# A change to a kernel

A Trainium2 kernel in raw Bass. Each change is traced through the code before it is run; then its result is given, and at the end why.

## The inputs

From the reference program:

~~~python
kernel_name = 'mk_gnn_ffn_d1_gnn_r8_eb9bb8'
~~~

The reference program's inputs, by name, type and shape:

~~~text
x: float32 [6250, 256]
src: int32 [100000]
dst: int32 [100000]
edge_weight: float32 [100000]
L0_gnn_Wq1: float32 [256, 256]
L0_gnn_bq1: float32 [256]
L0_gnn_Wk1: float32 [256, 256]
L0_gnn_bk1: float32 [256]
L0_gnn_Wv1: float32 [256, 256]
L0_gnn_bv1: float32 [256]
L0_gnn_We1: float32 [1, 256]
L0_gnn_Wskip1: float32 [256, 256]
L0_gnn_bskip1: float32 [256]
L0_gnn_Wbeta1: float32 [768, 1]
L0_gnn_Wq2: float32 [256, 256]
L0_gnn_bq2: float32 [256]
L0_gnn_Wk2: float32 [256, 256]
L0_gnn_bk2: float32 [256]
L0_gnn_Wv2: float32 [256, 256]
L0_gnn_bv2: float32 [256]
L0_gnn_We2: float32 [1, 256]
L0_gnn_Wskip2: float32 [256, 256]
L0_gnn_bskip2: float32 [256]
L0_gnn_Wbeta2: float32 [768, 1]
L0_ffn_gate_w: float32 [256, 8]
L0_ffn_gate_b: float32 [8]
L0_ffn_w1: float32 [8, 256, 1024]
L0_ffn_b1: float32 [8, 1024]
L0_ffn_w2: float32 [8, 1024, 256]
L0_ffn_b2: float32 [8, 256]
~~~

## The kernel

This version passes the check below. Parts that the changes do not touch are left out, as marked.

~~~python
from contextlib import ExitStack
import numpy as np
import concourse.bass as bass
from concourse import mybir
F32 = mybir.dt.float32
I32 = mybir.dt.int32
ALU = mybir.AluOpType
ACT = mybir.ActivationFunctionType
AX = mybir.AxisListType.X
ds = bass.ds
P = 128
NODES, EDGES, D, HEADS = 6250, 100000, 256, 8
HD = D // HEADS
LAYERS = 3
J = 4
SE = P * J
SUPER = -(-EDGES // SE)
NBLK = 50
REAL_BLK = -(-NODES // P)
NPAD = NBLK * P
U = 5
# ... lines 22 to 28 left out
AW = HD + 2
# ... lines 30 to 34 left out
FAR = 1 << 20
START = 1
EXPERTS, FF = 8, 1024
CAP = max(1, -(-5 * NODES // (4 * EXPERTS)))
# ... lines 39 to 44 stand in the diff
        self.eng, self.sem, self.per, self.start, self.base, self.n = eng, sem, per, start, start, 0
    def at(self, iteration, done=0):
        self.base, self.n = iteration * self.per + self.start, done
    def inc(self, ins):
        self.n += 1
        ins.then_inc(self.sem, 1)
    def wait(self):
        self.eng.wait_ge(self.sem, self.base + self.n)
# ... lines 53 to 58 left out
def build(nc, a, out):
    dram = lambda name, shape, dt=F32: nc.dram_tensor(name, shape, dt, kind="Internal").ap()
# ... lines 61 to 66 left out
    xn_dram = dram("xn_dram", (NPAD, D))
    slots_dram = dram("slots_dram", (EXPERTS * CAPP, D))
    y_dram = dram("y_dram", (EXPERTS * 2 * HALF, D))
    with ExitStack() as ctx:
# ... lines 71 to 76 left out
        psQ = pb("psQ", [P, 4, 512])
        psG = pb("psG", [P, 512])
        psA = pb("psA", [P, 512])
        psT = pb("psT", [P, 512])
# ... lines 81 to 85 left out
        ident = sb("ident", [P, P])
# ... lines 87 to 99 left out
        accT = sb("acc", [P, NBLK * HEADS * AW])
        acc = accT[:, :].rearrange("p (b h w) -> p b h w", b=NBLK, h=HEADS)
        accF = accT[:, :].rearrange("p (b w) -> p b w", b=NBLK)
        RING = 2 * U * J * 2 * D
# ... lines 104 to 143 left out
        def view(at, *shape, of=ringT, room=RING, dt=None):
            n = int(np.prod(shape))
            assert at + n <= room, (at, n)
            names = " ".join(f"d{i}" for i in range(len(shape)))
            flat = of[:, at:at + n]
            if dt is not None:
                flat = flat.bitcast(dt)
            if len(shape) == 1:
                return flat, at + n
            return flat.rearrange(f"p ({names}) -> p {names}",
                                  **{f"d{i}": x for i, x in enumerate(shape)}), at + n
# ... lines 155 to 173 left out
        EU = 5
        ACCN = NBLK * HEADS * AW
        o = 0
        wcat, o = view(o, 2, 4 * D)
# ... lines 178 to 181 left out
        hT, o = view(o, 2, 2, P)
# ... lines 183 to 190 left out
        ly, o2 = view(o2, EU, 2, D)
        lh, o2 = view(o2, EU, 2, D)
        GW = 2 * U * J * P
        GT = G[:, :, :, :, :].rearrange("p r i j n -> p (r i j n)")
        xr, o = view(0, EU, 2, D, of=GT, room=GW)
        hin, o = view(o, EU, 2, D, of=GT, room=GW)
# ... lines 197 to 208 left out
        hb_in = [sem(f"hb_in_{i}") for i in range(2)]
        pst = [sem(f"proj_stored_{i}") for i in range(EU)]
        PAIRS = NBLK // 2
        LOOPS = PAIRS // EU
# ... lines 213 to 238 left out
        def rounds(eng, n, body):
            body(0, True)
            with eng.Fori(1, n) as m:
                body(m, False)
        def block_of(eng, x):
            return x and eng.value_load(blkI[0:1, ds(x.k, 1)], min_val=0, max_val=NBLK - 1)
        ZERO_DMAS = 4
        ZW = EXPERTS * CAPP * D // (P * ZERO_DMAS)
        zeros = accT[:, 10 * SLOTS:10 * SLOTS + ZW]
        split = lambda x: x.rearrange("p n (h d) -> p n h d", h=HEADS)
        pair_rows = lambda dram_rows, it: dram_rows[ds(it * 2 * P, 2 * P), :].rearrange("(n p) d -> p n d", n=2)
        STORED = LOOPS * 32
        flat3 = lambda x: x.rearrange("p b e -> p (b e)")
        def held(eng):
            eng.sem_inc(s["held"], 1)
# ... lines 254 to 260 stand in the diff
        cum, o = view(o, NBLK, EXPERTS, of=accT, room=ACCN)
        tot, o = view(o, NBLK, EXPERTS, of=accT, room=ACCN)
        run, o = view(o, NBLK, EXPERTS, of=accT, room=ACCN)
        mx, o = view(o, NBLK, of=accT, room=ACCN)
        se, o = view(o, NBLK, of=accT, room=ACCN)
        ms, o = view(o, NBLK, of=accT, room=ACCN)
        pos, o = view(o, NBLK, of=accT, room=ACCN)
        base, o = view(o, NBLK, of=accT, room=ACCN)
        kept, o = view(o, NBLK, of=accT, room=ACCN)
        wgt, o = view(o, NBLK, of=accT, room=ACCN)
# ... lines 271 to 278 stand in the diff
        w1, o = view(o, 2, 2, FF)
        w2, o = view(o, 2, FF // P, D)
        xs, o = view(o, 2, CT, D)
# ... lines 282 to 289 stand in the diff
        fo, o = view(o, EU, D)
        fin, o = view(o, D)
        nn, o = view(o, D)
        ty, o = view(o, D)
        cl, o = view(o, D)
        idx5 = sb("idx5", [P, 2 * EU], I32)
        w_ex = [sem(f"w_ex_{i}") for i in range(2)]
        xs_in = [sem(f"xs_in_{i}") for i in range(2)]
        sc_in = [sem(f"sc_in_{i}") for i in range(EU)]
        sc_done = [sem(f"sc_done_{i}") for i in range(EU)]
        yg_in = [sem(f"yg_in_{i}") for i in range(EU)]
        x2_in = [sem(f"x2_in_{i}") for i in range(EU)]
# ... lines 302 to 317 stand in the diff
                        sp.wait_ge(sc_done[r], m * 16)
                    sp.dma_start(xsc[:, r, :], xn_dram[ds((m * EU + r) * P, P), :]).then_inc(sc_in[r], 16)
# ... lines 320 to 339 stand in the diff
                    sp.wait_ge(s["fo_done"], m * EU + r + 1)
                    sp.dma_start(x2b[:, r, :], x2_dram[ds((m * EU + r) * P, P), :]).then_inc(x2_in[r], 16)
        def moe_pool(pool):
            with pool.Fori(0, LOOPS) as m:
                for r in range(EU):
                    pool.wait_ge(s["h_ready"], m * EU + (LAYERS * PAIRS + r + 1 + EU))
                    for dst, src in ((xn_dram, ly), (x2_dram, lh)):
                        pool.dma_start(pair_rows(dst, m * EU + r), src[:, r, :, :]).then_inc(h_st[r], 16)
            pool.wait_ge(s["slots_ready"], 1)
            def scatter(m, first):
                for r in range(EU):
                    if not first:
                        pool.wait_ge(sc_done[r], m * 16)
                        held(pool)
                    pool.tensor_copy(idx5[:, r:r + 1], slotw[:, ds(m * EU + r, 1)]).then_inc(s["sidx"], 1)
# ... lines 355 to 361 left out
            with pool.Fori(0, EXPERTS // 2) as m:
                for r in range(2):
                    pool.wait_ge(s["y_ev"], m * (2 * CT) + (r * CT + CT + 2))
                    full = 2 * HALF // P
                    rest = 2 * HALF - full * P
                    pool.dma_start(y_dram[ds(m * (4 * HALF) + r * 2 * HALF, full * P), :]
                                   .rearrange("(t p) d -> p t d", p=P), yb[:, 0:full, :]).then_inc(s["y_st"], 16)
                    pool.dma_start(y_dram[ds(m * (4 * HALF) + (r * 2 * HALF + full * P), rest), :],
                                   yb[0:rest, full, :]).then_inc(s["y_st"], 16)
            pool.wait_ge(s["y_st"], EXPERTS * 32)
            with pool.Fori(0, SROUNDS) as m:
                for r in range(EU):
                    pool.wait_ge(s["fo_done"], m * EU + r + 1)
                    held(pool)
                    pool.tensor_copy(idx5[:, EU + r:EU + r + 1], slotr[:, ds(m * EU + r, 1)]).then_inc(s["gidx"], 1)
                    pool.wait_ge(s["gidx"], m * EU + r + 1)
                    held(pool)
                    pool.indirect_dma_start(yg[:, r, :], None, y_dram,
# ... lines 380 to 408 stand in the diff
                    act.dma_start(out[ds((m * EU + r) * P, P), :], fo[:, r, :]).then_inc(o_st[r], 16)
# ... lines 410 to 470 stand in the diff
            e8_bc = e8[:, :].unsqueeze(1).to_broadcast([P, NBLK, EXPERTS])
            c.link(dve.tensor_reduce(mx, lg, AX, ALU.max))
            c.link(dve.tensor_tensor(eq, lg, per_token(mx), ALU.subtract))
# ... lines 474 to 483 left out
            for e in range(EXPERTS):
                last = dve.tensor_tensor_scan(run[:, :, e], ones[:, 0:NBLK], psB[:, e:NGATE:EXPERTS], 0.0,
# ... lines 486 to 503 left out
            def add_bias(m, first):
                for r in range(2):
                    dve.wait_ge(w_ex[r], m * (5 * 16) + 5 * 16)
                    if r or not first:
                        dve.wait_ge(s["y_st"], m * 64 + r * 32)
                    for t in range(CT):
                        n = min(P, 2 * HALF - t * P)
                        bank = (psA, psT)[t % 2]
                        dve.wait_ge(s["y_mm"], m * (2 * CT) + (r * CT + t + 1 + 2 * CT))
                        dve.tensor_tensor(yb[0:n, t, :], bank[0:n, 0:D], b2b[0:n, r, :], ALU.add
                                          ).then_inc(s["y_ev"], 1)
# ... lines 515 to 535 left out
        def _(sp):
            sp.dma_start(lastI[0:KH, :], a["last"].to_broadcast([KH, SUPER - 1])).then_inc(s["last_in"], 16)
# ... lines 538 to 556 left out
            def turn(phase):
                for c in range(2):
                    sp.dma_start(wcat[:, c, :], a["wcat"][ds(phase * D + c * P, P), :]).then_inc(s["w_in"], 16)
                sp.dma_start(bias_bc[:, :], a["bcat"][ds(phase, 1), :].to_broadcast([P, 4 * D])
                             ).then_inc(s["w_in"], 16)
                sp.dma_start(we_next[:, :], a["we"][ds(phase, 1), :].to_broadcast([P, D])).then_inc(s["w_in"], 16)
            def rows_of(phase, source):
                with sp.Fori(0, LOOPS) as m:
                    for r in range(EU):
                        sp.wait_ge(s["h_ready"], phase * PAIRS + m * EU + r + 1)
                        sp.dma_start(xr[:, r, :, :], pair_rows(source, m * EU + r)).then_inc(xr_in[r], 16)
            def epilogue_weights(l):
                sp.dma_start(we_bc[:, :], a["we"][ds(l, 1), :].to_broadcast([P, D])).then_inc(s["e_in"], 16)
# ... lines 570 to 572 left out
            def edges(l):
# ... lines 574 to 576 left out
                def body(step, batch):
                    an = batch(0)
                    if an is None:
                        return
                    steps = [step(i) for i in range(U)]
                    blocks = [sp.value_load(blkI[0:1, ds(x.k, 1)], min_val=0, max_val=NBLK - 1) for x in steps]
                    for x, b in zip(steps, blocks):
                        sp.wait_ge(s["q_ready"], (x.n + 1) * 2)
                        sp.dma_start(qring[:, x.i, :], qx_dram[ds(b * P, P), D:QX]).then_inc(q_in[x.i], 16)
                    sp.wait_ge(s["scanned"], an.g + START)
                    sp.dma_start(res[:, :], res_dram[ds(steps[0].k * HEADS, PB), :]).then_inc(s["res_in"], 16)
                edge_loop(sp, l, body)
                sp.wait_ge(s["acc_done"], (l + 1) * STEPS + START)
                held(sp)
            sp.wait_ge(s["setup_done"], 1)
            turn(0)
            rows_of(0, a["x"])
            with sp.Fori(0, LAYERS - 1) as l:
                edges(l)
                epilogue_weights(l)
                turn(l + 1)
# ... lines 598 to 603 stand in the diff
                    sp.dma_start(xr[:, r, :, :], pair_rows(qx_dram[:, 0:D], m * EU + r)).then_inc(xr_in[r], 16)
                    sp.dma_start(lx[:, r, :, :], pair_rows(a["x"], m * EU + r)).then_inc(x_in[r], 16)
            moe_sync(sp)
        @block.gpsimd
        def _(pool):
            for name, n in (("q_ready", 2 * U), ("agg_done", RS), ("g_used", RS), ("v_used", RS), ("k_used", 2), ("et_done", 2),
                            ("w_dve", RS), ("w_act", RS), ("scaled", RS), ("tr_done", 2 * EU), ("hT_done", 2),
                            ("mm_done", 2), ("ev_done", 2), ("h_ready", EU), ("y_mm", 2 * CT),
                            ("y_ev", 2), ("fo_done", EU)):
                pool.sem_inc(s[name], n)
            for name in ("scanned", "pb_done", "alpha_ready", "acc_done", "oh_done", "chain_B", "act_B",
                         "h_cp"):
                pool.sem_inc(s[name], START)
# ... lines 617 to 637 left out
            def turn(phase):
                with pool.Fori(0, LOOPS) as m:
                    for r in range(EU):
                        pool.wait_ge(s["pout"], phase * PAIRS + m * EU + r + 1)
                        pool.dma_start(pair_rows(kv_dram, m * EU + r), kvb[:, r, :, :]).then_inc(pst[r], 16)
                        pool.dma_start(pair_rows(qx_dram, m * EU + r), qxb[:, r, :, :]).then_inc(pst[r], 16)
            def edges(l):
                pool.memset(accT[:, :], 0.0).then_inc(s["acc_zero"], 1)
# ... lines 646 to 648 left out
                def body(step, batch):
                    an = batch(0)
                    if an is None:
                        return
                    for i in range(U):
                        x = step(i)
                        pool.wait_ge(s["v_used"], x.n + 1)
                        if i == 0:
                            held(pool)
                            pool.tensor_copy(idxb[:, an.r, :, :], srcI[:, ds(x.k, U), :]).then_inc(s["idx_done"], 1)
                            pool.wait_ge(s["idx_done"], an.g + 1)
                        held(pool)
                        for j in range(J):
                            pool.indirect_dma_start(
                                kv[:, an.r, i, j, :], None, kv_dram,
                                bass.IndirectOffsetOnAxis(ap=idxb[:, an.r, i, j:j + 1], axis=0)
                            ).then_inc(kv_in[an.r][i], 16)
# ... lines 666 to 668 left out
            turn(0)
            with pool.Fori(0, LAYERS - 1) as l:
                edges(l)
                turn(l + 1)
            edges(LAYERS - 1)
            moe_pool(pool)
        @block.scalar
        def _(act):
            def deviations(it):
                act.wait_ge(s["ln_var"], it + 1)
                act.activation(sd[:, :], ve[:, :], ACT.Sqrt).then_inc(s["ln_sd"], 1)
            def mixing(it):
                act.wait_ge(s["z_ready"], it + 1)
                act.activation(ez[:, :], zc[:, :], ACT.Exp, scale=-1.0).then_inc(s["z_exp"], 1)
# ... lines 683 to 689 stand in the diff
                            act.wait_ge(s["mm_done"], gi + 1)
                            act.activation(hT[:, n, :, :].rearrange("p c t -> p (c t)"), (psG, psT)[n][:, 0:D],
                                           ACT.Copy).then_inc(s["hT_done"], 1)
            def edges(l):
                def build_G(x):
                    act.wait_ge(s["g_used"], x.n + 1)
                    for j in range(J):
                        act.activation(G[:, x.r, x.i, j, :], iota_r[:, :], ACT.Abs,
                                       bias=ndl[:, ds(x.k, 1), j]).then_inc(s["g_abs"], 1)
                def finish_G(x):
                    act.wait_ge(s["g_abs"], (x.n + 1) * J)
                    flat = G[:, x.r, x.i, :, :].rearrange("p j n -> p (j n)")
                    act.activation(flat, flat, ACT.Relu, bias=1.0, scale=-1.0).then_inc(s["g_ready"], 1)
# ... lines 703 to 707 left out
                def edge_term(x):
                    act.wait_ge(s["alpha_ready"], x.n + START)
# ... lines 710 to 715 left out
                def exponentials(bn):
                    act.wait_ge(s["chain_B"], bn.g * KB + 10 + START)
                    act.wait_ge(s["pb_done"], bn.g + START)
                    act.activation(pT[:, :], Dm[:, :], ACT.Exp, scale=SCALE).then_inc(s["act_B"], 1)
                    act.wait_ge(s["chain_B"], bn.g * KB + 11 + START)
                    act.activation(gx[:, :], gd[:, :], ACT.Exp, scale=SCALE).then_inc(s["act_B"], 1)
                def copy_weights(bn):
                    act.wait_ge(s["pb_done"], bn.g + 1 + START)
                    for name in ("w_dve", "w_act", "scaled"):
                        act.wait_ge(s[name], bn.g * U - U + RS)
                    act.activation(pB[:, bn.r, :, :, :].rearrange("p j s h -> p (j s h)"),
                                   psB[:, 128:128 + J * PB], ACT.Copy).then_inc(s["act_B"], 1)
                    act.activation(fB[:, bn.r, :, :].rearrange("p s h -> p (s h)"), psB[:, 64:64 + PB], ACT.Copy,
                                   bias=1.0).then_inc(s["act_B"], 1)
                def weight_column(x):
                    act.wait_ge(s["act_B"], x.batch.g * KACT + 3 + START)
                    act.wait_ge(s["g_used"], x.n - 1 + RS)
                    act.activation(W[:, x.half, :, :, HD], pB[:, x.r, :, x.i, :], ACT.Copy).then_inc(s["w_act"], 1)
                def keep_sums(x, b):
# ... lines 735 to 737 left out
                    act.activation(here, psA[:, 0:HEADS * AW], ACT.Copy).then_inc(s["acc_done"], 1)
                def body(step, batch):
                    for i in range(U):
                        b = block_of(act, step(i - LAG - 1))
                        if step(i + 1):
                            copy_OH(step(i + 1))
                        if i == 1 and batch(-1):
                            exponentials(batch(-1))
                        if step(i):
                            edge_term(step(i))
                        if step(i - LAG):
                            weight_column(step(i - LAG))
                        if step(i + 2):
                            build_G(step(i + 2))
                        if step(i - LAG - 1):
                            keep_sums(step(i - LAG - 1), b)
                        if step(i + 2):
                            finish_G(step(i + 2))
                        if i == 1 and batch(-1):
# ... lines 757 to 771 stand in the diff
            pe.wait_ge(s["steps_ready"], 1)
            for g in range(2):
                for i, arr in enumerate((srcF, dloc, ewF)):
                    bank = (psQ[:, 0, :], psQ[:, 1, :], psQ[:, 2, :], psQ[:, 3, :], psG[:, :], psA[:, :])[3 * g + i]
                    for j in range(J):
# ... lines 777 to 785 stand in the diff
                        pe.wait_ge(s["h_ready"], it + 1 + EU)
                        for n in range(2):
# ... lines 788 to 803 stand in the diff
                    pe.wait_ge(s["g_ready"], x.n + 1)
                    pe.wait_ge(s["oh_done"], x.n + START)
                    for j in range(J):
                        last = pe.transpose(psG[:, j * P:(j + 1) * P], G[:, x.r, x.i, j, :], ident[:, :])
                    last.then_inc(s["gt_done"], 1)
                def expand_q(x):
                    pe.wait_ge(s["oh_done"], x.n + 1 + START)
                    pe.wait_ge(q_in[x.i], (x.batch.g + 1) * 16)
                    for jj in range(2):
                        pe.wait_ge(s["et_done"], x.n * 2 + jj + 1)
                        for j in (2 * jj, 2 * jj + 1):
                            last = pe.matmul(psQ[:, j, 0:QW], OH[:, x.half, j, :], qring[:, x.i, :],
                                             start=True, stop=True)
                        last.then_inc(s["q_ready"], 1)
                def turn_scores(bn):
                    pe.wait_ge(s["alpha_ready"], (bn.g + 1) * U + START)
                    pe.wait_ge(s["chain_B"], bn.g * KB + START)
# ... lines 821 to 825 left out
                def maxima_up(bn):
                    pe.wait_ge(s["act_B"], bn.g * KACT + START)
                    pe.wait_ge(s["chain_B"], bn.g * KB + 2 + START)
# ... lines 829 to 831 left out
                def maxima_down(bn):
                    pe.wait_ge(s["chain_B"], bn.g * KB + 5 + START)
# ... lines 834 to 836 left out
                def turn_weights(bn):
                    pe.wait_ge(s["chain_B"], bn.g * KB + KB + START)
                    held(pe)
                    pe.matmul(psB[:, 64:64 + PB], crossOH[:, :], gm[:, :], start=True, stop=True)
                    pe.wait_ge(s["act_B"], bn.g * KACT + 1 + START)
# ... lines 842 to 846 left out
                def add_up(x):
                    pe.wait_ge(s["w_dve"], x.n + 1 + RS)
                    pe.wait_ge(s["w_act"], x.n + 1 + RS)
                    pe.wait_ge(s["acc_done"], x.n + START)
# ... lines 851 to 861 left out
                def body(step, batch):
                    for i in range(U):
                        b = block_of(pe, step(i - LAG - 1))
                        if step(i + 1):
                            turn_G(step(i + 1))
                        if step(i - LAG - 1):
                            add_up(step(i - LAG - 1))
                            add_before(step(i - LAG - 1), b)
                        if i == 0 and batch(-1):
                            maxima_up(batch(-1))
                        if step(i + 1):
                            expand_q(step(i + 1))
                        if i == 0 and batch(-1):
                            maxima_down(batch(-1))
                        if i == 1 and batch(-1):
                            turn_weights(batch(-1))
# ... lines 878 to 888 stand in the diff
            setup = Chain(dve, s["setup_chain"])
            dve.wait_ge(s["iotas"], 8)
            dve.tensor_copy(iota_r[:, :], iota_i[:, 0:P])
# ... lines 892 to 900 left out
            dve.tensor_scalar(ident[:, :], iota_r[:, :], iota_c[:, 0:1], None, ALU.is_equal)
# ... lines 902 to 931 left out
            for g in range(2):
                for i, dst in enumerate((srcI, ndl, ewT)):
                    bank = (psQ[:, 0, :], psQ[:, 1, :], psQ[:, 2, :], psQ[:, 3, :], psG[:, :], psA[:, :])[3 * g + i]
# ... lines 935 to 961 left out
            def layer_norm(x, y, it, free):
                ln.at(it)
                for n in range(2):
                    last = dve.bn_stats(stats[:, n, :], x[:, n, :])
                ln.link(last)
                held(dve)
                for n in range(2):
                    last = dve.bn_aggr(mv[:, n, :], stats[:, n, :])
                ln.link(last)
                dve.tensor_scalar(ve[:, :], mv[:, :, 1], 1e-5, None, ALU.add).then_inc(s["ln_var"], 1)
                dve.wait_ge(s["ln_sd"], it + 1)
                ln.link(dve.reciprocal(rstd[:, :], sd[:, :]))
                free()
                for n in range(2):
                    last = dve.tensor_scalar(y[:, n, :], x[:, n, :], mv[:, n, 0:1], rstd[:, n:n + 1],
                                             ALU.subtract, ALU.mult)
                last.then_inc(s["h_ready"], 1)
            ep = Chain(dve, s["ep_chain"], 12)
            def epilogue(l, m, r, free):
                it = l * PAIRS + m * EU + r
# ... lines 982 to 991 left out
                dve.wait_ge(xr_in[r], ((l + 1) * LOOPS + m + 1) * 16)
# ... lines 993 to 997 left out
                dve.wait_ge(s["z_exp"], it + 1)
# ... lines 999 to 1006 left out
            def turn(phase, source):
                dve.wait_ge(s["w_in"], (phase + 1) * (4 * 16))
                held(dve)
                def take(m, r, first):
                    it = phase * PAIRS + m * EU + r
                    pc.at(it)
                    if not first:
                        dve.wait_ge(pst[r], phase * STORED + m * 32)
                    for n in range(2):
                        dve.wait_ge(s["mm_done"], it * 2 + n + 1 + 2)
                        dve.tensor_tensor(kvb[:, r, n, :], psQ[:, 2 * n, :], bias_bc[:, 0:2 * D], ALU.add)
                        dve.tensor_tensor(qxb[:, r, n, 0:2 * D], psQ[:, 2 * n + 1, :], bias_bc[:, 2 * D:],
                                          ALU.add).then_inc(s["ev_done"], 1)
                    dve.wait_ge(s["ev_done"], it * 2 + 2 + 2)
                    pc.link(dve.tensor_tensor(qprod, qxb[:, r, :, D:2 * D],
                                              we_next[:, :].unsqueeze(1).to_broadcast([P, 2, D]), ALU.mult))
                    dve.tensor_reduce(qxb[:, r, :, 2 * D:QX], split(qprod), AX, ALU.add).then_inc(s["pout"], 1)
                def round_(m, first):
                    for r in range(EU):
                        source(m, r)
                        if r > 0:
                            take(m, r - 1, first)
                        elif not first:
                            take(m - 1, EU - 1, isinstance(m, int) and m == 1)
                round_(0, True)
                round_(1, False)
                with dve.Fori(2, LOOPS) as m:
                    round_(m, False)
                take(LOOPS - 1, EU - 1, False)
                dve.wait_ge(s["pout"], (phase + 1) * PAIRS)
                held(dve)
            def input_rows(m, r):
                dve.wait_ge(xr_in[r], (m + 1) * 16)
                layer_norm(xr[:, r, :, :], hin[:, r, :, :], m * EU + r,
                           lambda: dve.wait_ge(s["tr_done"], (m * EU + r) * 2 + 2))
            def edges(l):
                dve.wait_ge(s["acc_zero"], l + 1)
                dve.wait_ge(s["cross_in"], U * 16)
                def scores(x):
                    dve.wait_ge(s["alpha_ready"], x.n + START)
# ... lines 1047 to 1086 left out
                def maxima_4(bn):
# ... lines 1088 to 1090 left out
                    dve.wait_ge(s["act_B"], bn.g * KACT + 2 + START)
                    cb.inc(dve.scalar_tensor_tensor(gm[:, :], ident[0:PB, 0:PB], gx[:, 0:1], ident[0:PB, 0:PB],
                                                    ALU.mult, ALU.subtract))
                def weigh(x):
                    dve.wait_ge(s["act_B"], x.batch.g * KACT + 3 + START)
# ... lines 1096 to 1099 left out
                    dve.tensor_tensor(W[:, x.half, :, :, HD + 1], pB[:, x.r, :, x.i, :],
                                      ewT[:, ds(x.k, 1), :].rearrange("p k j -> p (k j)").unsqueeze(2)
                                      .to_broadcast([P, J, HEADS]), ALU.mult).then_inc(s["w_dve"], 1)
                def rescale(x, b):
                    here = acc[:, ds(b, 1), :, :].rearrange("p b h w -> p (b h) w")
                    dve.wait_ge(s["act_B"], x.batch.g * KACT + 4 + START)
                    dve.wait_ge(s["acc_done"], x.n + START)
                    dve.tensor_tensor(here, here, fB[:, x.r, x.i, :].unsqueeze(2).to_broadcast([P, HEADS, AW]),
                                      ALU.mult).then_inc(s["scaled"], 1)
                def body(step, batch):
                    for i in range(U):
                        if step(i):
                            scores(step(i))
                        if i == 0 and batch(-1):
                            maxima_1(batch(-1))
                        if step(i - LAG):
                            weigh(step(i - LAG))
                        b = block_of(dve, step(i - LAG))
                        if i == 0 and batch(-1):
                            maxima_2(batch(-1))
                        if i == 1 and batch(-1):
                            maxima_4(batch(-1))
                        if step(i):
                            reduce_scores(step(i))
                        if step(i - LAG):
                            rescale(step(i - LAG), b)
                        if i == 0 and batch(-1):
                            maxima_3(batch(-1))
                edge_loop(dve, l, body)
                dve.wait_ge(s["acc_done"], (l + 1) * STEPS + START)
# ... lines 1130 to 1134 left out
                held(dve)
            turn(0, input_rows)
            with dve.Fori(0, LAYERS - 1) as l:
                edges(l)
                def result_rows(m, r):
                    last = epilogue(l, m, r, lambda: dve.wait_ge(
                        s["tr_done"], ((l + 1) * PAIRS + m * EU + r) * 2 + 2))
                    last.then_inc(s["h_ready"], 1)
# ... lines 1143 to 1148 stand in the diff
                    add.link(epilogue(LAYERS - 1, m, r, lambda: None))
                    dve.wait_ge(x_in[r], (m + 1) * 16)
# ... lines 1151 to 1158 stand in the diff
    from concourse.bass_utils import run_bass_kernel_spmd
    g = {k: np.asarray(v) for k, v in inputs.items()}
    gnn = lambda name, layer: g[f"L0_gnn_{name}{min(layer, 1) + 1}"]
    pad = SUPER * SE - EDGES
    dst = np.concatenate([g["dst"], np.full(pad, FAR, np.int32)]).reshape(SUPER, SE)
    arrays = {
# ... lines 1165 to 1169 left out
        "wcat": np.concatenate([np.concatenate([gnn(n, l) for n in ("Wk", "Wv", "Wskip", "Wq")], axis=1)
                                for l in range(LAYERS)]),
# ... lines 1172 to 1191 left out
~~~

## The check

Each version is built for the chip and then run in the instruction-level simulator with its race detector on. The run must end, and the outputs must be finite and agree with the reference within bounds. A version can fail by a data race, a semaphore race, a deadlock, NaN or inf, wrong values, a read of memory that it has not written, or a refusal by the build. The simulator fills memory that was never written with NaN and refuses most reads of bytes that still belong to an earlier tile.

## Change 1, to the kernel above

~~~diff
--- before.py
+++ after.py
@@ -39,6 +39,7 @@
 CAPP = 1024
 CT = CAPP // P
 HALF = 489
+HALVES = ((0, 512), (512, 2 * HALF - 512))
 assert NB % 2 == 1 and NBLK % 10 == 0 and 2 * HALF >= CAP
 class Chain:
     def __init__(self, eng, sem, per=None, start=0):
@@ -254,7 +255,6 @@
         NGATE = NBLK * EXPERTS
         o = 0
         hm, o = view(o, FF // P, 2 * HALF, of=accT, room=ACCN)
-        lg, o = view(o, NBLK, EXPERTS, of=accT, room=ACCN)
         ex, o = view(o, NBLK, EXPERTS, of=accT, room=ACCN)
         eq, o = view(o, NBLK, EXPERTS, of=accT, room=ACCN)
         oh, o = view(o, NBLK, EXPERTS, of=accT, room=ACCN)
@@ -271,8 +271,6 @@
         slf, o = view(o, NBLK, of=accT, room=ACCN)
         slotw, o = view(o, NBLK, of=accT, room=ACCN, dt=I32)
         slotr, o = view(o, NBLK, of=accT, room=ACCN, dt=I32)
-        gb_bc, o = view(o, EXPERTS, of=accT, room=ACCN)
-        gw, o = view(o, 2, EXPERTS, of=accT, room=ACCN)
         b1c, o = view(o, 2, FF // P, of=accT, room=ACCN)
         b2b, o = view(o, 2, D, of=accT, room=ACCN)
         o = 0
@@ -282,8 +280,10 @@
         xsT, o1 = view(o, 2, CAPP)
         xsc, _ = view(o, EU, D)
         yb, _ = view(o1, CT, D)
-        hbg, o = view(o1, 2, D)
-        hTg, o = view(o, 2, 2, P)
+        o = RING - (NBLK + 3) * EXPERTS
+        lg, o = view(o, NBLK, EXPERTS)
+        gb_bc, o = view(o, EXPERTS)
+        gw, o = view(o, 2, EXPERTS)
         o = 0
         yg, o = view(o, EU, D)
         x2b, o = view(o, EU, D)
@@ -302,16 +302,35 @@
         o_st = [sem(f"o_stored_{i}") for i in range(EU)]
         G_ALL = LAYERS * NBLK
         SROUNDS = NBLK // EU
+        def slot_of(m, r, ahead):
+            return (m, r) if not ahead else (m, 1) if r == 0 else (m + 1, 0)
+        def experts(eng, body):
+            with eng.Fori(0, EXPERTS // 2 - 1) as m:
+                for r in range(2):
+                    body(m, r, True)
+            for r in range(2):
+                body(EXPERTS // 2 - 1, r, r == 0)
         def moe_sync(sp):
             for i in range(EU):
                 sp.wait_ge(h_st[i], LOOPS * 32)
-            for c in range(2):
-                sp.dma_start(gw[:, c, :], a["gate_w"][c * P:(c + 1) * P, :]).then_inc(s["gate_in"], 16)
-            sp.dma_start(gb_bc, a["gate_b"].to_broadcast([P, EXPERTS])).then_inc(s["gate_in"], 16)
-            with sp.Fori(0, PAIRS) as m:
-                for r in range(2):
-                    sp.wait_ge(s["tr_done"], m * 2 + (G_ALL + r - 1 + 2 * EU))
-                    sp.dma_start(hbg[:, r, :], xn_dram[ds((m * 2 + r) * P, P), :]).then_inc(hb_in[r], 16)
+            def weights(m, r):
+                sp.wait_ge(s["y_mm"], m * (2 * CT) + (r * CT + CT))
+                for c in range(2):
+                    sp.dma_start(w1[:, r, c, :], a["w1"][ds(m * (2 * D) + (r * D + c * P), P), :]
+                                 ).then_inc(w_ex[r], 16)
+                sp.dma_start(w2[:, r, :, :], a["w2"][ds(m * (2 * FF) + r * FF, FF), :]
+                             .rearrange("(f p) d -> p f d", p=P)).then_inc(w_ex[r], 16)
+                sp.dma_start(b1c[:, r, :], a["b1"][ds(m * (2 * P) + r * P, P), :]).then_inc(w_ex[r], 16)
+                if not isinstance(m, int):
+                    sp.wait_ge(s["y_ev"], m * (2 * CT) + (r * CT - CT + 2))
+                sp.dma_start(b2b[:, r, :], a["b2"][ds(m * 2 + r, 1), :].to_broadcast([P, D])
+                             ).then_inc(w_ex[r], 16)
+            def slots(m, r):
+                sp.dma_start(xs[:, r, :, :], slots_dram[ds(m * (2 * CAPP) + r * CAPP, CAPP), :]
+                             .rearrange("(t p) d -> p t d", p=P)).then_inc(xs_in[r], 16)
+            sp.wait_ge(s["mm_done"], G_ALL + NBLK + 2)
+            for r in range(2):
+                weights(0, r)
             def load_rows(m, first):
                 for r in range(EU):
                     if not first:
@@ -320,20 +339,12 @@
             rounds(sp, SROUNDS, load_rows)
             for r in range(EU):
                 sp.wait_ge(sc_done[r], SROUNDS * 16)
-            with sp.Fori(0, EXPERTS // 2) as m:
+            for r in range(2):
+                slots(0, r)
+            with sp.Fori(1, EXPERTS // 2) as m:
                 for r in range(2):
-                    sp.wait_ge(s["y_mm"], m * (2 * CT) + (r * CT + CT))
-                    for c in range(2):
-                        sp.dma_start(w1[:, r, c, :], a["w1"][ds(m * (2 * D) + (r * D + c * P), P), :]
-                                     ).then_inc(w_ex[r], 16)
-                    sp.dma_start(w2[:, r, :, :], a["w2"][ds(m * (2 * FF) + r * FF, FF), :]
-                                 .rearrange("(f p) d -> p f d", p=P)).then_inc(w_ex[r], 16)
-                    sp.dma_start(b1c[:, r, :], a["b1"][ds(m * (2 * P) + r * P, P), :]).then_inc(w_ex[r], 16)
-                    sp.wait_ge(s["y_ev"], m * (2 * CT) + (r * CT - CT + 2 + CT))
-                    sp.dma_start(b2b[:, r, :], a["b2"][ds(m * 2 + r, 1), :].to_broadcast([P, D])
-                                 ).then_inc(w_ex[r], 16)
-                    sp.dma_start(xs[:, r, :, :], slots_dram[ds(m * (2 * CAPP) + r * CAPP, CAPP), :]
-                                 .rearrange("(t p) d -> p t d", p=P)).then_inc(xs_in[r], 16)
+                    weights(m, r)
+                    slots(m, r)
             sp.wait_ge(s["y_st"], EXPERTS * 32)
             with sp.Fori(0, SROUNDS) as m:
                 for r in range(EU):
@@ -380,29 +391,27 @@
                                             bass.IndirectOffsetOnAxis(ap=idx5[:, EU + r:EU + r + 1], axis=0)
                                             ).then_inc(yg_in[r], 16)
         def moe_act(act):
-            with act.Fori(0, PAIRS) as m:
-                for r in range(2):
-                    act.wait_ge(s["tr_done"], m * 2 + (G_ALL + r + 1 + 2 * EU))
-                    act.wait_ge(s["mm_done"], m * 2 + (G_ALL + r + 1))
-                    act.activation(hTg[:, r, :, :].rearrange("p c t -> p (c t)"), psG[:, 0:D], ACT.Copy
-                                   ).then_inc(s["hT_done"], 1)
             act.wait_ge(s["lm_ready"], 1)
             act.activation(flat3(ex), flat3(eq), ACT.Exp).then_inc(s["ex_ready"], 1)
-            with act.Fori(0, EXPERTS // 2) as m:
-                for r in range(2):
-                    e16 = m * 32 + r * 16
-                    for b in range(4):
-                        act.wait_ge(s["xt_ps"], m * 8 + (r * 4 + b + 1))
-                        act.activation(xsT[:, :, b * 2 * P:(b + 1) * 2 * P].rearrange("p c (t e) -> p t c e", t=2),
-                                       psQ[:, b, :].rearrange("p (t c e) -> p t c e", t=2, c=2), ACT.Copy
-                                       ).then_inc(s["xt_cp"], 1)
-                    act.wait_ge(w_ex[r], m * (5 * 16) + 5 * 16)
-                    act.wait_ge(s["y_mm"], m * (2 * CT) + (r * CT + 2 * CT))
-                    for q in range(2 * (FF // P)):
-                        f, half = q // 2, q % 2
-                        act.wait_ge(s["h_mm"], e16 + (q + 1))
-                        act.activation(hm[:, f, half * HALF:(half + 1) * HALF], psQ[:, q % 4, 0:HALF], ACT.Relu,
-                                       bias=b1c[:, r, f:f + 1]).then_inc(s["h_cp"], 1)
+            def take_slots(m, r):
+                for b in range(4):
+                    act.wait_ge(s["xt_ps"], m * 8 + (r * 4 + b + 1))
+                    act.activation(xsT[:, :, b * 2 * P:(b + 1) * 2 * P].rearrange("p c (t e) -> p t c e", t=2),
+                                   psQ[:, b, :].rearrange("p (t c e) -> p t c e", t=2, c=2), ACT.Copy
+                                   ).then_inc(s["xt_cp"], 1)
+            def hidden(m, r, more):
+                act.wait_ge(w_ex[r], m * (5 * 16) + 5 * 16)
+                act.wait_ge(s["y_mm"], m * (2 * CT) + (r * CT + 2 * CT))
+                for q in range(2 * (FF // P)):
+                    half, f = divmod(q, FF // P)
+                    at, n = HALVES[half]
+                    act.wait_ge(s["h_mm"], m * 32 + (r * 16 + q + 1))
+                    act.activation(hm[:, f, at:at + n], psQ[:, q % 4, 0:n], ACT.Relu,
+                                   bias=b1c[:, r, f:f + 1]).then_inc(s["h_cp"], 1)
+                if more:
+                    take_slots(*slot_of(m, r, 1))
+            take_slots(0, 0)
+            experts(act, hidden)
             with act.Fori(0, SROUNDS) as m:
                 for r in range(EU):
                     act.wait_ge(s["fo_done"], m * EU + (r + 1 + EU))
@@ -410,61 +419,46 @@
             for r in range(EU):
                 act.wait_ge(o_st[r], SROUNDS * 16)
         def moe_pe(pe):
-            pe.wait_ge(s["gate_in"], 3 * 16)
-            with pe.Fori(0, PAIRS) as m:
-                for r in range(2):
-                    pe.wait_ge(hb_in[r], m * 16 + 16)
-                    pe.wait_ge(s["hT_done"], m * 2 + (G_ALL + r + 2))
-                    for c in range(2):
-                        last = pe.transpose(psG[:, c * P:(c + 1) * P], hbg[:, r, c * P:(c + 1) * P], ident[:, :])
-                    last.then_inc(s["tr_done"], 1)
-                    pe.wait_ge(s["hT_done"], m * 2 + (G_ALL + r + 1 + 2))
-                    pe.wait_ge(s["ev_done"], m * 2 + (G_ALL + r + 1))
-                    for c in range(2):
-                        last = pe.matmul(psQ[:, r, 0:EXPERTS], hTg[:, r, c, :], gw[:, c, :],
-                                         start=(c == 0), stop=(c == 1))
-                    last.then_inc(s["mm_done"], 1)
             pe.wait_ge(s["oh_ready"], 1)
             pe.matmul(psT[:, 0:NGATE], tri[:, :], flat3(oh), start=True, stop=True)
             pe.matmul(psB[:, 0:NGATE], ones[:, :], flat3(oh), start=True, stop=True).then_inc(s["cnt_mm"], 1)
-            with pe.Fori(0, EXPERTS // 2) as m:
-                for r in range(2):
-                    e16 = m * 32 + r * 16
-                    pe.wait_ge(xs_in[r], m * 16 + 16)
-                    pe.wait_ge(s["h_cp"], e16 + START)
-                    for b in range(4):
-                        for t in range(2):
-                            for c in range(2):
-                                last = pe.transpose(psQ[:, b, (2 * t + c) * P:(2 * t + c + 1) * P],
-                                                    xs[:, r, 2 * b + t, c * P:(c + 1) * P], ident[:, :])
-                        last.then_inc(s["xt_ps"], 1)
-                    pe.wait_ge(s["xt_cp"], m * 8 + (r * 4 + 4))
-                    pe.wait_ge(w_ex[r], m * (5 * 16) + 5 * 16)
-                    for q in range(2 * (FF // P)):
-                        f, half = q // 2, q % 2
-                        if q >= 4:
-                            pe.wait_ge(s["h_cp"], e16 + (q - 3) + START)
+            def turn_slots(m, r):
+                pe.wait_ge(xs_in[r], m * 16 + 16)
+                pe.wait_ge(s["h_cp"], m * 32 + r * 16 + START)
+                for b in range(4):
+                    for t in range(2):
                         for c in range(2):
-                            last = pe.matmul(psQ[:, q % 4, 0:HALF], w1[:, r, c, f * P:(f + 1) * P],
-                                             xsT[:, c, half * HALF:(half + 1) * HALF],
-                                             start=(c == 0), stop=(c == 1))
-                        last.then_inc(s["h_mm"], 1)
-                    pe.wait_ge(s["h_cp"], e16 + 16 + START)
-                    for t in range(CT):
-                        n = min(P, 2 * HALF - t * P)
-                        bank = (psA, psT)[t % 2]
-                        pe.wait_ge(s["y_ev"], m * (2 * CT) + (r * CT + t + 1))
-                        for f in range(FF // P):
-                            last = pe.matmul(bank[0:n, 0:D], hm[:, f, t * P:t * P + n], w2[:, r, f, :],
-                                             start=(f == 0), stop=(f == FF // P - 1))
-                        last.then_inc(s["y_mm"], 1)
+                            last = pe.transpose(psQ[:, b, (2 * t + c) * P:(2 * t + c + 1) * P],
+                                                xs[:, r, 2 * b + t, c * P:(c + 1) * P], ident[:, :])
+                    last.then_inc(s["xt_ps"], 1)
+            def expert(m, r, more):
+                e16 = m * 32 + r * 16
+                pe.wait_ge(s["xt_cp"], m * 8 + (r * 4 + 4))
+                pe.wait_ge(w_ex[r], m * (5 * 16) + 5 * 16)
+                for q in range(2 * (FF // P)):
+                    half, f = divmod(q, FF // P)
+                    at, n = HALVES[half]
+                    if q >= 4:
+                        pe.wait_ge(s["h_cp"], e16 + (q - 3) + START)
+                    for c in range(2):
+                        last = pe.matmul(psQ[:, q % 4, 0:n], w1[:, r, c, f * P:(f + 1) * P],
+                                         xsT[:, c, at:at + n], start=(c == 0), stop=(c == 1))
+                    last.then_inc(s["h_mm"], 1)
+                for t in range(CT):
+                    if t % (CT // 2) == 0:
+                        pe.wait_ge(s["h_cp"], e16 + (8 if t == 0 else 16) + START)
+                        if t and more:
+                            turn_slots(*slot_of(m, r, 1))
+                    n = min(P, 2 * HALF - t * P)
+                    bank = (psA, psT)[t % 2]
+                    pe.wait_ge(s["y_ev"], m * (2 * CT) + (r * CT + t + 1))
+                    for f in range(FF // P):
+                        last = pe.matmul(bank[0:n, 0:D], hm[:, f, t * P:t * P + n], w2[:, r, f, :],
+                                         start=(f == 0), stop=(f == FF // P - 1))
+                    last.then_inc(s["y_mm"], 1)
+            turn_slots(0, 0)
+            experts(pe, expert)
         def moe_dve(dve):
-            dve.wait_ge(s["gate_in"], 3 * 16)
-            with dve.Fori(0, PAIRS) as m:
-                for r in range(2):
-                    dve.wait_ge(s["mm_done"], m * 2 + (G_ALL + r + 1 + 2))
-                    dve.tensor_tensor(lg[:, ds(m * 2 + r, 1), :].rearrange("p b e -> p (b e)"),
-                                      psQ[:, r, 0:EXPERTS], gb_bc, ALU.add).then_inc(s["ev_done"], 1)
             dve.wait_ge(s["ev_done"], G_ALL + NBLK + 2)
             c = Chain(dve, s["route"])
             per_token = lambda v: v.unsqueeze(2).to_broadcast([P, NBLK, EXPERTS])
@@ -598,6 +592,9 @@
                 rows_of(l + 1, qx_dram[:, 0:D])
             edges(LAYERS - 1)
             epilogue_weights(LAYERS - 1)
+            for c in range(2):
+                sp.dma_start(gw[:, c, :], a["gate_w"][c * P:(c + 1) * P, :]).then_inc(s["gate_in"], 16)
+            sp.dma_start(gb_bc, a["gate_b"].to_broadcast([P, EXPERTS])).then_inc(s["gate_in"], 16)
             with sp.Fori(0, LOOPS) as m:
                 for r in range(EU):
                     sp.wait_ge(s["h_ready"], m * EU + (LAYERS * PAIRS + r + 1))
@@ -683,7 +680,7 @@
             def turn(phase, of_source):
                 with act.Fori(0, LOOPS) as m:
                     for r in range(EU):
-                        of_source(m * EU + r)
+                        of_source(m, r)
                         for n in range(2):
                             gi = (phase * PAIRS + m * EU + r) * 2 + n
                             act.wait_ge(s["tr_done"], gi + 1 + 2 * EU)
@@ -757,15 +754,15 @@
                             copy_weights(batch(-1))
                 edge_loop(act, l, body)
             act.wait_ge(s["setup_done"], 1)
-            turn(0, deviations)
+            turn(0, lambda m, r: deviations(m * EU + r))
             with act.Fori(0, LAYERS - 1) as l:
                 edges(l)
-                turn(l + 1, lambda it: mixing(l * PAIRS + it))
+                turn(l + 1, lambda m, r: mixing(l * PAIRS + m * EU + r))
             edges(LAYERS - 1)
-            with act.Fori(0, LOOPS) as m:
-                for r in range(EU):
-                    mixing(m * EU + ((LAYERS - 1) * PAIRS + r))
-                    deviations(m * EU + (PAIRS + r))
+            def last_rows(m, r):
+                mixing(m * EU + ((LAYERS - 1) * PAIRS + r))
+                deviations(m * EU + (PAIRS + r))
+            turn(LAYERS, last_rows)
             moe_act(act)
         @block.tensor
         def _(pe):
@@ -777,9 +774,7 @@
                         last = pe.transpose(bank[:, j * P:j * P + KH], arr[0:KH, g, j:SE:J], ident[0:KH, 0:KH])
                     last.then_inc(s["setup_t"], 1)
             pe.wait_ge(s["setup_done"], 1)
-            def turn(phase):
-                pe.wait_ge(s["w_in"], (phase + 1) * (4 * 16))
-                held(pe)
+            def turn(phase, rows, products):
                 with pe.Fori(0, LOOPS) as m:
                     for r in range(EU):
                         it = phase * PAIRS + m * EU + r
@@ -788,16 +783,14 @@
                             pe.wait_ge(s["hT_done"], it * 2 + n + 1)
                             for c in range(2):
                                 last = pe.transpose((psG, psT)[n][:, c * P:(c + 1) * P],
-                                                    hin[:, r, n, c * P:(c + 1) * P], ident[:, :])
+                                                    rows[:, r, n, c * P:(c + 1) * P], ident[:, :])
                             last.then_inc(s["tr_done"], 1)
                         for n in range(2):
                             pe.wait_ge(s["hT_done"], it * 2 + n + 1 + 2)
                             pe.wait_ge(s["ev_done"], it * 2 + n + 1)
-                            for half in range(2):
+                            for sums, weights in products(n):
                                 for c in range(2):
-                                    last = pe.matmul(psQ[:, 2 * n + half, :], hT[:, n, c, :],
-                                                     wcat[:, c, half * 2 * D:(half + 1) * 2 * D],
-                                                     start=(c == 0), stop=(c == 1))
+                                    last = pe.matmul(sums, hT[:, n, c, :], weights(c), start=(c == 0), stop=(c == 1))
                             last.then_inc(s["mm_done"], 1)
             def edges(l):
                 def turn_G(x):
@@ -878,11 +871,19 @@
                         if i == U - 1 and batch(0):
                             turn_scores(batch(0))
                 edge_loop(pe, l, body)
-            turn(0)
+            def project(phase):
+                pe.wait_ge(s["w_in"], (phase + 1) * (4 * 16))
+                held(pe)
+                turn(phase, hin, lambda n: [(psQ[:, 2 * n, :], lambda c: wcat[:, c, 0:2 * D]),
+                                            (psQ[:, 2 * n + 1, :], lambda c: wcat[:, c, 2 * D:4 * D])])
+            project(0)
             with pe.Fori(0, LAYERS - 1) as l:
                 edges(l)
-                turn(l + 1)
+                project(l + 1)
             edges(LAYERS - 1)
+            pe.wait_ge(s["gate_in"], 3 * 16)
+            held(pe)
+            turn(LAYERS, ly, lambda n: [(psQ[:, 2 * n, 0:EXPERTS], lambda c: gw[:, c, :])])
             moe_pe(pe)
         @block.vector
         def _(dve):
@@ -1143,6 +1144,12 @@
                 turn(l + 1, result_rows)
             edges(LAYERS - 1)
             add = Chain(dve, s["add_input"], 2)
+            def gate_logits(m, r):
+                it = m * EU + (LAYERS * PAIRS + r)
+                for n in range(2):
+                    dve.wait_ge(s["mm_done"], it * 2 + n + 1 + 2)
+                    dve.tensor_tensor(lg[:, ds((m * EU + r) * 2 + n, 1), :].rearrange("p b e -> p (b e)"),
+                                      psQ[:, 2 * n, 0:EXPERTS], gb_bc, ALU.add).then_inc(s["ev_done"], 1)
             def last_rows(m, first):
                 for r in range(EU):
                     add.at(m * EU + r)
@@ -1151,8 +1158,15 @@
                     if not first:
                         dve.wait_ge(h_st[r], m * 32)
                     add.link(dve.tensor_tensor(lh[:, r, :, :], hin[:, r, :, :], lx[:, r, :, :], ALU.add))
-                    layer_norm(lh[:, r, :, :], ly[:, r, :, :], m * EU + (PAIRS + r), lambda: None)
+                    layer_norm(lh[:, r, :, :], ly[:, r, :, :], m * EU + (PAIRS + r),
+                               lambda: dve.wait_ge(s["tr_done"], (m * EU + r) * 2 + (2 * LAYERS * PAIRS + 2)))
+                    if r > 0:
+                        gate_logits(m, r - 1)
+                    elif not first:
+                        gate_logits(m - 1, EU - 1)
+            dve.wait_ge(s["gate_in"], 3 * 16)
             rounds(dve, LOOPS, last_rows)
+            gate_logits(LOOPS - 1, EU - 1)
             moe_dve(dve)
 def kernel(**inputs):
     import concourse.bacc as bacc
~~~

### Trace

**1. Hunks in order.**
- `HALVES` splits 978 columns as 512 + 466.
- `lg`, `gb_bc`, `gw` leave `accT` for the last 424 columns of the ring. `hbg` and `hTg` disappear.
- `moe_sync` loads expert weights before the scatter, and slots after it.
- ACT and PE turn the next expert's slots inside the current expert.
- The gate loop leaves the MoE part. `turn(LAYERS, ly, ...)` on PE, `turn(LAYERS, last_rows)` on ACT and `gate_logits` on DVE replace it.
- The gate DMAs move on SP to after `epilogue_weights(LAYERS - 1)`.
- `layer_norm`'s `free` in the last rows becomes a `tr_done` wait.

**2. Ring layout.** RING = 2·5·4·2·256 = 20480. `w1` takes 0–4096, `w2` 4096–8192, `xs` 8192–12288, `xsT` 12288–14336 and `yb` 14336–16384. `lg` begins at 20480 − 53·8 = 20056, `gb_bc` at 20456, `gw` at 20464, ending at 20480. The bound assertion holds and no MoE view overlaps. Where `ly`, `lh`, `lx` and the epilogue temporaries sit is in omitted lines 183–190. Their overlap with 20056 or with `hT` cannot be read from the print.

**3. Are the tail bytes still gather ring when `gw` lands?** SP's `edges` ends with `sp.wait_ge(s["acc_done"], (l + 1) * STEPS + START)`. `acc_done` is incremented by ACT after PE's `add_up`, which waits on `w_dve` and `w_act`, so gather readers are finished. DVE and PE both wait `gate_in` 48, the full count of three DMAs, so a partial count cannot release them.

**4. Counts of the fourth phase.** LAYERS·PAIRS = 75. `h_ready` starts at 5 and stands at 80 after three phases. PE for row 0 waits 75+1+5 = 81, the first `layer_norm` of the last rows. Row 24 waits 105 = 5+100.
For `tr_done` (start 10, 160 after three phases), `free` for row k needs 2k+152, hence rows 0..k−5 transposed. That is the previous user of `ly[r]`. Row 5 needs 162, row 0's two transposes. The pool's stores from the same slot are covered by `h_st[r], m * 32`.

**5. `hT` and PSUM.** gi runs 150..199. ACT waits `tr_done` gi+11 and `mm_done` gi+1; with a start of 2, that means matmuls through gi−2, the last reader of `hT[n]`. PE waits `hT_done` gi+1 before rewriting psG/psT, and gi+3 before the matmul reads `hT[n]`. `ev_done` ≥ gi+1 means logits through gi−2 have left bank 2n. Banks 0 and 2 alternate, so DVE and PE never share one at once. Operands are 128×128 by 128×8 into 8 fp32 columns, with `start=(c == 0)`. Legal.

**6. Can DVE, ACT and PE lock?** DVE row k: epilogue (needs ACT `mixing` k), `layer_norm` (needs `deviations` k), then `gate_logits` k−1. ACT does mixing k, deviations k, then waits for transposes k, which need only `h_ready` k and earlier `hT` copies. PE's matmul k needs `ev_done` of k−1, which DVE gives after `layer_norm` k; that is already done because transposes k needed `h_ready` k. `gate_logits` k−1 needs matmul k−1, which needs logits k−2, already taken. At m=1, r=0 the call is `gate_logits(0, 4)`; the tail call covers row 24. `ev_done` ends at 2+150+50 = 202, exactly what `moe_dve` awaits. No cycle.

**7. Early weights.** SP first waits `h_st[i]` at LOOPS·32, so both stores of every row are finished, then `mm_done` 202, the last gate matmul. By then `hT`, `ly`, `wcat` and all epilogue reads of `accT` are over. `weights(0, r)` waits `y_mm` 8 and 16, already met by its start of 16. `b1c` follows hm 7824 + ex/eq/oh 1200 + cum/tot/run 1200 + ten vectors of 50 = 10724. `b2b` ends at 11252, below 13600. The routing vectors end at 10724, so DMA and routing do not touch. `lg` is read from 20056 during this time, clear of `w1`/`w2` and of `xsc` at 12288–13568.

**8. Later weights and slots.** For expert e = 2m+r ≥ 2, `y_mm` ≥ 8e+8 = 16+8(e−1): experts 0..e−2 are finished, so slot r of `w1`, `w2`, `b1c` is free. `y_ev` ≥ 8e−6 = 2+8(e−1): `b2b[r]`'s reader e−2 is finished. For m=1, r=0 that is 10, eight evictions. The constant −6 is added to a register product, as `bn.g * U - U + RS` also subtracts. `xs[r]` was read by the transposes of e−2, issued on PE before its `y_mm`; matmuls complete in program order by the Trainium skill's tensor-engine page, so `y_mm` covers them.

**9. Hidden layer order.** q=0..7 makes columns 0–511 for f=0..7; q=8..15 makes 512–977. y tiles t=0..3 read to column 511 and need `h_cp` e16+8+START; t=4..7 read 512–977 and need +16. Both waits are present at `t % (CT // 2) == 0`. Tile 7 has 978−896 = 82 rows. ACT's rewrite of `hm` waits `y_mm` 16+8e, all prior experts. Width 512 fp32 fills one bank, the PSUM page's limit for one matmul.

**10. Slots turned mid-expert.** At t=4, PE has `h_cp` e16+16+START, so ACT has read all psQ banks and transposes may overwrite them. `xt_ps` follows every h matmul in PE order, so ACT's write to `xsT` comes after its reads. The next expert waits all four `xt_cp` before touching psQ. ACT calls `take_slots` after its sixteen copies, matching PE.
Does the xs wait deadlock? Expert e+1's slots need experts only through e−1 for `y_mm` and `y_ev`. DVE's add for e−1 waits stores of e−2, which the pool issues. No dependence on e's remaining tiles.
`slot_of` gives (m,1), (m+1,0); the peeled pair is (3,0) with more, then (3,1) without: eight experts, seven look-aheads plus `turn_slots(0, 0)`.

**11. First expert.** PE's `turn_slots(0, 0)` waits `xs_in[0]` 16. SP issued that after all `sc_done`, so `xsT` over `xsc` is safe. psQ's gate reads precede `oh_ready` on DVE. psT's transposes were copied before `hT_done` allowed the last matmul, so the `tri` matmul is clear.

**12. Weighing.** No count, slot or bank disagrees. The riskiest new accesses are `ly` shared by DVE, PE and the pool's stores, closed by `free`'s `tr_done` wait with `h_st`, and `xsT`/psQ reuse mid-expert, closed by the `h_cp` +16 wait. What remains is the unseen placement of `ly`/`lh`/`lx` against the ring tail and `hT`. The forecast is a pass.

Verdict before the run: it passes the check (chance of passing: 82 in 100).

### Result

The version passed the check.

## Why change 1 passed

A near version failed with a data race:

~~~text
RaceCondition: Single-core race (core 0)
WRITE(s_ring) without proper synchronization with prior op READ(s_ring) which is PE instruction #12293, but this WRITE is only synchronized with PE instructions through #12284. The current op is SDMA packets on HWDGE queue of SP (qSPDynamicHW) engines 0,1,2,3,4,5,6,7,8,9,10,11,12,13,14,15 (#1068 on engine 0).
Prior Instruction I-11389 :  PE Matmult wait:S[ev_done]>=R[PE_tmp_11375] out=[dt.float32@psQ_set:[[2048, 128], [1, 8]]] in=[dt.float32@s_ring_set+20464:[[20480, 128], [1, 8]], dt.float32@s_ring_set+4352:[[20480, 128], [1, 128]]] start_tensor_calc=True stop_tensor_calc=False tile_size=(128, 128) tile_position=(0, 0) 
[cut]
~~~

From that version to this one:

~~~diff
--- before.py
+++ after.py
@@ -322,5 +322,6 @@
                              .rearrange("(f p) d -> p f d", p=P)).then_inc(w_ex[r], 16)
                 sp.dma_start(b1c[:, r, :], a["b1"][ds(m * (2 * P) + r * P, P), :]).then_inc(w_ex[r], 16)
-                sp.wait_ge(s["y_ev"], m * (2 * CT) + (r * CT - CT + 2 + CT))
+                if not isinstance(m, int):
+                    sp.wait_ge(s["y_ev"], m * (2 * CT) + (r * CT - CT + 2))
                 sp.dma_start(b2b[:, r, :], a["b2"][ds(m * 2 + r, 1), :].to_broadcast([P, D])
                              ).then_inc(w_ex[r], 16)
@@ -328,4 +329,5 @@
                 sp.dma_start(xs[:, r, :, :], slots_dram[ds(m * (2 * CAPP) + r * CAPP, CAPP), :]
                              .rearrange("(t p) d -> p t d", p=P)).then_inc(xs_in[r], 16)
+            sp.wait_ge(s["mm_done"], G_ALL + NBLK + 2)
             for r in range(2):
                 weights(0, r)
~~~

The easiest place to break is the early expert-weight load. Without a wait it could run while the last gate matmuls are pending, and `w2` lies over `hT` in the ring. `sp.wait_ge(s["mm_done"], G_ALL + NBLK + 2)` keeps it right: 150 + 50 + 2 = 202, which is the start of 2, 150 from three projection phases and 50 gate products. The preceding `h_st` waits show that the `ly` and `lh` rows were stored; through DVE's order they also cover the gate matmuls of earlier rows, but not PE's last reads of `hT`.

The near version lacks that wait. Its message names a matmul writing eight psQ columns and reading `s_ring` at 20464 (`gw`) and 4352, with the SP write ordered only through PE #12284 and the read at #12293. Offset 4352 lies in `w2` slot 0 (4096 to 6144), so the write is likely the first expert's `w2` load; its range is cut off.

The near version's other differing line is a second fault, not run. For `weights(0, 1)` its `y_ev` wait is 10, eight evictions past the start of 2, while the slots those evictions need are issued later on SP. This version skips the wait when `m` is an int and lowers it by 8 otherwise. The message and the code decide the race; the code alone shows this second fault, which the run shown did not report.

On a chip. No chip run of this version is shown, and a pass in the simulator leaves that open.

The trace in hindsight. The forecast was right. No step that the result rests on proved false; step 2's "no MoE view overlaps" holds only for the views it lists, since `xsc` starts at 12288 with `xsT`, as steps 7 and 11 allow for. Step 7 decided it: it put `mm_done` 202 before the early weights and said that `hT` was free by then, which is what the near version's race confirms. Step 12 ranked `ly` and `xsT`/psQ reuse as riskier than this pair. Step 8 recounted the new `y_ev` target, 8e − 6, correctly, and step 10 found no lock. Steps 2 and 12 left open where `ly`, `lh`, `lx` and the epilogue temporaries sit; the pass shows no reported conflict there in the simulator. Step 3's claim that the gather readers are finished rests partly on left-out lines.

To carry over. When a load is hoisted ahead of a phase boundary into a reused buffer, check that its waits cover the last reader of the old contents at those offsets, here PE's matmul on `hT`, and not merely a neighbouring store. Check too that no wait kept with it needs work queued later on the same issuing engine.
